# First version of a four-stage software-pipelined ViT tower (patch embedding, squared causal attention with RoPE, routed-LoRA attention) in raw Bass with hand-placed semaphores

A Trainium2 kernel in raw Bass, reviewed for correctness before it was run.

## The reference

~~~python
import numpy as np
import jax
import jax.numpy as jnp
def _softmax(x, axis=-1):
    return jax.nn.softmax(x, axis=axis)
def _gelu(x):
    return jax.nn.gelu(x, approximate=True)
def _silu(x):
    return jax.nn.silu(x)
def _sigmoid(x):
    return jax.nn.sigmoid(x)
def _layernorm(x, axis=-1, eps=1e-05):
    m = jnp.mean(x, axis=axis, keepdims=True)
    v = jnp.var(x, axis=axis, keepdims=True)
    return (x - m) / jnp.sqrt(v + eps)
def _scatter_add(tgt, idx, src, axis=0):
    return tgt.at[idx].add(src)
def _segment_sum(src, seg, n):
    return jax.ops.segment_sum(src, seg, n)
kernel_name = 'mk_vit_tower_d1_tok_img768_r4_277655'
def setup_inputs(seed: int=0):
    np.random.seed(seed)
    _w = jnp.asarray
    def _rec_inputs():
        import jax
        import jax.numpy as jnp
        _rk = jax.random.key(seed)
        x = -0.000356955 + 1 * jax.random.normal(jax.random.fold_in(_rk, 1), (64, 3, 96, 96), jnp.float32)
        return x
    x = _rec_inputs()
    def _L0_tok_setup():
        import jax, jax.numpy as jnp
        import numpy as np
        IMAGE_SIZE = 224
        PATCH = 16
        HIDDEN = 192
        C = 3
        key = jax.random.key(seed)
        k1, k2, k3 = jax.random.split(key, 3)
        img = jax.random.normal(k1, (128, C, IMAGE_SIZE, IMAGE_SIZE), dtype=jnp.float32)
        d_in = C * PATCH * PATCH
        bound = 1.0 / np.sqrt(d_in)
        W = jax.random.uniform(k2, (HIDDEN, d_in), jnp.float32, -bound, bound)
        b = jax.random.uniform(k3, (HIDDEN,), jnp.float32, -bound, bound)
        return {'img': img, 'W': W, 'b': b}
    _L0_tok_all = _L0_tok_setup()
    _L0_tok_in = {k: v for k, v in _L0_tok_all.items() if k in ('W', 'b')}
    del _L0_tok_all
    def _L0_attn_setup():
        import jax, jax.numpy as jnp
        import numpy as np
        D_MODEL = 192
        N_HEAD = 12
        D_HEAD = D_MODEL // N_HEAD
        N_CTX = 512
        ROPE_BASE = float(N_CTX)
        SCALE = 1
        EPS = 1e-06
        def _rope_tables(seq_len):
            inv_freq = 1.0 / ROPE_BASE ** (jnp.arange(0, D_HEAD, 2, dtype=jnp.float32) / D_HEAD)
            t = jnp.arange(seq_len, dtype=jnp.float32)
            freqs = jnp.outer(t, inv_freq)
            return (jnp.cos(freqs), jnp.sin(freqs))
        def _rmsnorm(x, g):
            return x * jax.lax.rsqrt(jnp.mean(x * x, axis=-1, keepdims=True) + EPS) * g
        def _apply_rope(x, cos, sin):
            d = D_HEAD // 2
            x1, x2 = (x[..., :d], x[..., d:])
            c = cos[None, :, None, :]
            s = sin[None, :, None, :]
            return jnp.concatenate([x1 * c + x2 * s, -x1 * s + x2 * c], axis=-1)
        key = jax.random.key(seed)
        ks = jax.random.split(key, 10)
        sd = 1.0 / np.sqrt(D_MODEL)
        x = jax.random.normal(ks[0], (2, N_CTX, D_MODEL), jnp.float32)
        Wq = jax.random.uniform(ks[1], (D_MODEL, D_MODEL), jnp.float32, -sd, sd)
        bq = jax.random.uniform(ks[2], (D_MODEL,), jnp.float32, -sd, sd)
        Wk = jax.random.uniform(ks[3], (D_MODEL, D_MODEL), jnp.float32, -sd, sd)
        bk = jax.random.uniform(ks[4], (D_MODEL,), jnp.float32, -sd, sd)
        Wv = jax.random.uniform(ks[5], (D_MODEL, D_MODEL), jnp.float32, -sd, sd)
        bv = jax.random.uniform(ks[6], (D_MODEL,), jnp.float32, -sd, sd)
        Wo = jax.random.uniform(ks[7], (D_MODEL, D_MODEL), jnp.float32, -sd, sd)
        g = 1.0 + 0.1 * jax.random.normal(ks[8], (D_HEAD,), jnp.float32)
        return {'x': x, 'Wq': Wq, 'bq': bq, 'Wk': Wk, 'bk': bk, 'Wv': Wv, 'bv': bv, 'Wo': Wo, 'g': g}
    _L0_attn_all = _L0_attn_setup()
    _L0_attn_in = {k: v for k, v in _L0_attn_all.items() if k in ('Wq', 'bq', 'Wk', 'bk', 'Wv', 'bv', 'Wo', 'g')}
    del _L0_attn_all
    def _L0_ffn_setup():
        import jax, jax.numpy as jnp
        import numpy as np
        DIM = 192
        NUM_HEADS = 12
        HEAD_DIM = DIM // NUM_HEADS
        SCALE = HEAD_DIM ** (-0.5)
        NUM_EXPERTS = 8
        RANK = 16
        ALPHA = 32
        TOPK = 2
        SCALING = ALPHA / RANK
        B, S = (8, 256)
        key = jax.random.key(seed)
        ks = jax.random.split(key, 12)
        d, e, r = (DIM, NUM_EXPERTS, RANK)
        inp = {'x': jax.random.normal(ks[0], (B, S, d), jnp.float32), 'Wg': jax.random.normal(ks[1], (e, d), jnp.float32) * 0.02, 'bg': jax.random.normal(ks[2], (e,), jnp.float32) * 0.02, 'Wqkv': jax.random.normal(ks[3], (3 * d, d), jnp.float32) * 0.02, 'bqkv': jax.random.normal(ks[4], (3 * d,), jnp.float32) * 0.02, 'Wproj': jax.random.normal(ks[5], (d, d), jnp.float32) * 0.02, 'bproj': jax.random.normal(ks[6], (d,), jnp.float32) * 0.02, 'A': jax.random.normal(ks[7], (e, r, d), jnp.float32) * 0.05, 'ba': jax.random.normal(ks[8], (e, r), jnp.float32) * 0.02, 'Bm': jax.random.normal(ks[9], (e, 3 * d, r), jnp.float32) * 0.05, 'bb': jax.random.normal(ks[10], (e, 3 * d), jnp.float32) * 0.02}
        return inp
    _L0_ffn_all = _L0_ffn_setup()
    _L0_ffn_in = {k: v for k, v in _L0_ffn_all.items() if k in ('Wg', 'bg', 'Wqkv', 'bqkv', 'Wproj', 'bproj', 'A', 'ba', 'Bm', 'bb')}
    del _L0_ffn_all
    return {'x': x, 'L0_tok_W': _L0_tok_in['W'], 'L0_tok_b': _L0_tok_in['b'], 'L0_attn_Wq': _L0_attn_in['Wq'], 'L0_attn_bq': _L0_attn_in['bq'], 'L0_attn_Wk': _L0_attn_in['Wk'], 'L0_attn_bk': _L0_attn_in['bk'], 'L0_attn_Wv': _L0_attn_in['Wv'], 'L0_attn_bv': _L0_attn_in['bv'], 'L0_attn_Wo': _L0_attn_in['Wo'], 'L0_attn_g': _L0_attn_in['g'], 'L0_ffn_Wg': _L0_ffn_in['Wg'], 'L0_ffn_bg': _L0_ffn_in['bg'], 'L0_ffn_Wqkv': _L0_ffn_in['Wqkv'], 'L0_ffn_bqkv': _L0_ffn_in['bqkv'], 'L0_ffn_Wproj': _L0_ffn_in['Wproj'], 'L0_ffn_bproj': _L0_ffn_in['bproj'], 'L0_ffn_A': _L0_ffn_in['A'], 'L0_ffn_ba': _L0_ffn_in['ba'], 'L0_ffn_Bm': _L0_ffn_in['Bm'], 'L0_ffn_bb': _L0_ffn_in['bb']}
def reference(x, L0_tok_W, L0_tok_b, L0_attn_Wq, L0_attn_bq, L0_attn_Wk, L0_attn_bk, L0_attn_Wv, L0_attn_bv, L0_attn_Wo, L0_attn_g, L0_ffn_Wg, L0_ffn_bg, L0_ffn_Wqkv, L0_ffn_bqkv, L0_ffn_Wproj, L0_ffn_bproj, L0_ffn_A, L0_ffn_ba, L0_ffn_Bm, L0_ffn_bb):
    import jax
    import jax.numpy as jnp
    def _L0_tok_ref(img, W, b):
        import jax, jax.numpy as jnp
        import numpy as np
        IMAGE_SIZE = 224
        PATCH = 16
        HIDDEN = 192
        C = 3
        B, Cc, H, Wd = img.shape
        hp, wp = (H // PATCH, W // PATCH if False else Wd // PATCH)
        hp = H // PATCH
        x = img.reshape(B, Cc, hp, PATCH, wp, PATCH)
        x = x.transpose(0, 2, 4, 1, 3, 5)
        x = x.reshape(B, hp * wp, Cc * PATCH * PATCH)
        return jnp.einsum('bld,hd->blh', x, W) + b
    def _L0_attn_ref(x, Wq, bq, Wk, bk, Wv, bv, Wo, g):
        import jax, jax.numpy as jnp
        import numpy as np
        D_MODEL = 192
        N_HEAD = 12
        D_HEAD = D_MODEL // N_HEAD
        N_CTX = 512
        ROPE_BASE = float(N_CTX)
        SCALE = 1
        EPS = 1e-06
        def _rope_tables(seq_len):
            inv_freq = 1.0 / ROPE_BASE ** (jnp.arange(0, D_HEAD, 2, dtype=jnp.float32) / D_HEAD)
            t = jnp.arange(seq_len, dtype=jnp.float32)
            freqs = jnp.outer(t, inv_freq)
            return (jnp.cos(freqs), jnp.sin(freqs))
        def _rmsnorm(x, g):
            return x * jax.lax.rsqrt(jnp.mean(x * x, axis=-1, keepdims=True) + EPS) * g
        def _apply_rope(x, cos, sin):
            d = D_HEAD // 2
            x1, x2 = (x[..., :d], x[..., d:])
            c = cos[None, :, None, :]
            s = sin[None, :, None, :]
            return jnp.concatenate([x1 * c + x2 * s, -x1 * s + x2 * c], axis=-1)
        B, S, _ = x.shape
        q = (x @ Wq.T + bq).reshape(B, S, N_HEAD, D_HEAD)
        k = (x @ Wk.T + bk).reshape(B, S, N_HEAD, D_HEAD)
        v = (x @ Wv.T + bv).reshape(B, S, N_HEAD, D_HEAD)
        cos, sin = _rope_tables(S)
        q = _apply_rope(_rmsnorm(q, g), cos, sin)
        k = _apply_rope(_rmsnorm(k, g), cos, sin)
        scores = jnp.einsum('bqhd,bkhd->bhqk', q, k)
        causal = jnp.tril(jnp.ones((S, S), dtype=x.dtype))
        pattern = jnp.square(scores / D_HEAD) * causal
        z = jnp.einsum('bhqk,bkhd->bqhd', pattern, v).reshape(B, S, D_MODEL)
        return z @ Wo.T * SCALE
    def _L0_ffn_ref(x, Wg, bg, Wqkv, bqkv, Wproj, bproj, A, ba, Bm, bb):
        import jax, jax.numpy as jnp
        import numpy as np
        DIM = 192
        NUM_HEADS = 12
        HEAD_DIM = DIM // NUM_HEADS
        SCALE = HEAD_DIM ** (-0.5)
        NUM_EXPERTS = 8
        RANK = 16
        ALPHA = 32
        TOPK = 2
        SCALING = ALPHA / RANK
        B, S = (8, 256)
        b, s, d = x.shape
        t = b * s
        xf = x.reshape(t, d)
        probs = jax.nn.softmax(xf @ Wg.T + bg, axis=-1)
        top_w, top_idx = jax.lax.top_k(probs, TOPK)
        combine = jnp.zeros((t, NUM_EXPERTS), x.dtype).at[jnp.arange(t)[:, None], top_idx].add(top_w)
        h = jnp.einsum('td,erd->ter', xf, A) + ba
        hw = h * combine[:, :, None]
        delta = jnp.einsum('ter,eor->to', hw, Bm) + combine @ bb
        delta = delta * SCALING
        qkv = xf @ Wqkv.T + bqkv + delta
        qkv = qkv.reshape(b, s, 3, NUM_HEADS, HEAD_DIM)
        qkv = jnp.transpose(qkv, (2, 0, 3, 1, 4))
        q, k, v = (qkv[0], qkv[1], qkv[2])
        attn = jax.nn.softmax(jnp.einsum('bhsd,bhtd->bhst', q, k) * SCALE, axis=-1)
        out = jnp.einsum('bhst,bhtd->bhsd', attn, v)
        out = jnp.transpose(out, (0, 2, 1, 3)).reshape(b, s, d)
        return out @ Wproj.T + bproj
    h = _L0_tok_ref(x, L0_tok_W, L0_tok_b)
    h = h + _L0_attn_ref(_layernorm(h, axis=-1), L0_attn_Wq, L0_attn_bq, L0_attn_Wk, L0_attn_bk, L0_attn_Wv, L0_attn_bv, L0_attn_Wo, L0_attn_g)
    h = h + _L0_ffn_ref(_layernorm(h, axis=-1), L0_ffn_Wg, L0_ffn_bg, L0_ffn_Wqkv, L0_ffn_bqkv, L0_ffn_Wproj, L0_ffn_bproj, L0_ffn_A, L0_ffn_ba, L0_ffn_Bm, L0_ffn_bb)
    return h
_drawn_inputs = setup_inputs
def setup_inputs(seed=0):
    import zlib
    import numpy as np
    out = dict(_drawn_inputs(seed))
    spreads = {}
    factors = {'L0_attn_bq': 2.869,
     'L0_attn_bk': 2.908,
     'L0_ffn_Wg': 8.0,
     'L0_ffn_bg': 8.0,
     'L0_ffn_bqkv': 6.944,
     'L0_ffn_A': 8.0,
     'L0_ffn_ba': 8.0,
     'L0_ffn_Bm': 8.0,
     'L0_ffn_bb': 8.0,
     'L0_ffn_bproj': 8.0}
    for name, (base, spread) in spreads.items():
        noise = np.random.default_rng([zlib.crc32(name.encode()), seed]).standard_normal(out[name].shape)
        drawn = base * np.exp(spread * noise) if base else spread * noise
        out[name] = jnp.asarray(drawn.astype(out[name].dtype))
    for name, factor in factors.items():
        out[name] = (out[name] * factor).astype(out[name].dtype)
    return out
~~~

## The kernel

A first version; none has passed the check yet.

The kernel packs three 36-token images into a 108-row tile and runs 22 tiles through four stages, so that each step works on tile n's embedding, n-1's first attention, n-2's routing and projection, and n-3's softmax attention. Each engine unrolls a prologue, runs a two-step loop and drains, and `Step.wait` turns a stage and a lag into a semaphore count. Heads are permuted on the host so that each score round uses one 32-row strip of the PE array. Image separation comes from the keep mask in block one and from three extra contraction rows in block two.

~~~python
import concourse.bass as bass
from concourse import mybir
from contextlib import ExitStack
def vit_tower(nc, x_tiles, w_tok, b_tok, w_qkv1, w_o1, g_rows, rope_rows, causal_keep,
              w_gate, w_qkv2, w_lora, w_proj, b_proj, image_rows, identity, out):
    fp32 = mybir.dt.float32
    ALU = mybir.AluOpType
    ACT = mybir.ActivationFunctionType
    AX = mybir.AxisListType
    TILES, P, CK, T = x_tiles.shape
    D = w_tok.shape[2]
    H = 12
    DH = D // H
    HALF = DH // 2
    D2 = D - P
    HG = 3
    HPG = H // HG
    SLOT = P // HPG
    ROUNDS = HPG
    HR = HG
    E = 8
    R = w_lora.shape[0]
    RANK = R // E
    KX = DH + 3
    LN_EPS = 1e-5
    RMS_EPS = 1e-6
    LORA_SCALE = 2.0
    SM_SCALE = DH ** -0.5
    STAGES = 4
    with ExitStack() as ctx:
        def sb(name, shape):
            return ctx.enter_context(nc.sbuf_tensor(name, shape, fp32))
        def bank(name):
            return ctx.enter_context(nc.psum_tensor(name, [P, 512], fp32))
        def sem(name):
            return ctx.enter_context(nc.semaphore(name))
        tok_w = sb("tok_w", [P, CK, D])
        tok_b = sb("tok_b", [T, D])
        qkv1_w0 = sb("qkv1_w0", [P, 3 * D])
        qkv1_w1 = sb("qkv1_w1", [D2 + 1, 3 * D])
        o1_w0 = sb("o1_w0", [P, D])
        o1_w1 = sb("o1_w1", [D2, D])
        gate_w0 = sb("gate_w0", [P, R + E])
        gate_w1 = sb("gate_w1", [D2 + 1, R + E])
        qkv2_w0 = sb("qkv2_w0", [P, 3 * D])
        qkv2_w1 = sb("qkv2_w1", [D2 + 1 + E, 3 * D])
        lora_w = sb("lora_w", [R, 3 * D])
        proj_w0 = sb("proj_w0", [P, D])
        proj_w1 = sb("proj_w1", [D2, D])
        proj_b = sb("proj_b", [T, D])
        ident = sb("ident", [P, P])
        keep = sb("keep", [T, T])
        g_sb = sb("g_sb", [T, 2 * DH])
        rope_sb = sb("rope_sb", [T, 2 * DH])
        rope = sb("rope", [T, 2 * DH])
        minus_half = sb("minus_half", [T, 2 * H])
        x_sb = [sb(f"x_sb{i}", [P, CK, T]) for i in range(2)]
        out_sb = [sb(f"out_sb{i}", [T, D]) for i in range(2)]
        h0 = [sb(f"h0_{i}", [T, D]) for i in range(2)]
        qk1 = [sb(f"qk1_{i}", [T, 2 * H, DH]) for i in range(2)]
        v1 = [sb(f"v1_{i}", [T, D]) for i in range(2)]
        h1 = [sb(f"h1_{i}", [T, D]) for i in range(2)]
        h1b = [sb(f"h1b_{i}", [T, D]) for i in range(2)]
        v2 = [sb(f"v2_{i}", [T, H, DH + 1]) for i in range(2)]
        stat0 = sb("stat0", [T, 6])
        mv0 = sb("mv0", [T, 2])
        var0 = sb("var0", [T, 1])
        rstd0 = sb("rstd0", [T, 1])
        xn = sb("xn", [T, 2 * P])
        xnT = sb("xnT", [P, 2, T])
        sq = sb("sq", [T, 2 * H, DH])
        ss = sb("ss", [T, 2 * H])
        ms = sb("ms", [T, 2 * H])
        rms = sb("rms", [T, 2 * H])
        qkn = sb("qkn", [T, 2 * H, DH])
        own = sb("own", [T, 2 * H, DH])
        other = sb("other", [T, 2 * H, DH])
        slot1 = sb("slot1", [T, 2 * H, SLOT])
        qk1T = sb("qk1T", [P, 2, HG, T])
        pat = sb("pat", [T, H, T])
        z1 = sb("z1", [T, D])
        z1T = sb("z1T", [P, 2, T])
        stat1 = sb("stat1", [T, 6])
        mv1 = sb("mv1", [T, 2])
        var1 = sb("var1", [T, 1])
        rstd1 = sb("rstd1", [T, 1])
        xc = sb("xc", [T, 2 * P])
        x2T = sb("x2T", [P, 2, T])
        nmax = sb("nmax", [T, 1])
        ex = sb("ex", [T, 2 * E])
        exsum = sb("exsum", [T, 1])
        rsum = sb("rsum", [T, 1])
        lora_scale = sb("lora_scale", [T, 1])
        top = sb("top", [T, E])
        top2 = sb("top2", [T, E])
        rest = sb("rest", [T, 2 * E])
        picked = sb("picked", [T, E])
        hw = sb("hw", [T, E, RANK])
        catT = sb("catT", [P, 2, T])
        slot2 = sb("slot2", [T, 2 * H, SLOT])
        qk2T = sb("qk2T", [P, 2, HG, T])
        smax = sb("smax", [T, H])
        prob = sb("prob", [T, H, T])
        probT = sb("probT", [T, H, T])
        rden = sb("rden", [T, H])
        z2 = sb("z2", [T, H, DH])
        z2T = sb("z2T", [P, 2, T])
        banks = [bank(f"bank{i}") for i in range(8)]
        ps_tok = banks[0][0:T, 0:D]
        ps_xnT = banks[0][:, D:D + 2 * T]
        ps_qk1 = banks[2][0:T, 0:2 * D]
        ps_gate = banks[2][0:T, 0:R + E]
        ps_qk2 = banks[2][0:T, 0:2 * D]
        ps_v1 = banks[1][0:T, 0:D]
        ps_x2T = banks[1][:, D:D + 2 * T]
        ps_v2 = banks[7][0:T, 0:D]
        ps_slot1T = [banks[3][:, 0:HG * T], banks[4][:, 0:HG * T]]
        ps_s1 = [banks[3 + i % 2][0:T, 0:HR * T] for i in range(ROUNDS)]
        ps_z1 = banks[4][0:T, 0:D]
        ps_z1T = banks[4][:, D:D + 2 * T]
        ps_y1 = banks[3][0:T, 0:D]
        ps_slot2T = [banks[5][:, 0:HG * T], banks[6][:, 0:HG * T]]
        ps_s2 = [banks[5 + i % 2][0:T, 0:HR * T] for i in range(ROUNDS)]
        ps_pT = [banks[7 - i % 2][0:T, 0:HR * T] for i in range(ROUNDS)]
        ps_z2 = banks[6][0:T, 0:H * (DH + 1)]
        ps_z2T = banks[6][:, 256:256 + 2 * T]
        ps_y2 = banks[5][0:T, 0:D]
        weights_in = sem("weights_in")
        consts_in = sem("consts_in")
        slots_in = sem("slots_in")
        zeros_set = sem("zeros_set")
        fills_set = sem("fills_set")
        rope_set = sem("rope_set")
        x_in = [sem(f"x_in{i}") for i in range(2)]
        out_stored = sem("out_stored")
        tok_done = sem("tok_done")
        h0_set = sem("h0_set")
        stat0_set = sem("stat0_set")
        mv0_set = sem("mv0_set")
        var0_set = sem("var0_set")
        rstd0_set = sem("rstd0_set")
        xn_set = sem("xn_set")
        xnT_done = sem("xnT_done")
        xnT_copied = sem("xnT_copied")
        qk1_done = sem("qk1_done")
        v1_done = sem("v1_done")
        qk1_copied = sem("qk1_copied")
        v1_copied = sem("v1_copied")
        sq_set = sem("sq_set")
        ss_set = sem("ss_set")
        ms_set = sem("ms_set")
        rms_set = sem("rms_set")
        qkn_set = sem("qkn_set")
        own_set = sem("own_set")
        other_set = sem("other_set")
        slot1_set = sem("slot1_set")
        slot1T_done = [sem(f"slot1T_done{i}") for i in range(2)]
        slot1T_copied = [sem(f"slot1T_copied{i}") for i in range(2)]
        s1_done = [sem(f"s1_done{i}") for i in range(ROUNDS)]
        square_set = [sem(f"square_set{i}") for i in range(ROUNDS)]
        pat_set = [sem(f"pat_set{i}") for i in range(ROUNDS)]
        z1_done = sem("z1_done")
        z1_copied = sem("z1_copied")
        z1T_done = sem("z1T_done")
        z1T_copied = sem("z1T_copied")
        y1_done = sem("y1_done")
        h1_set = sem("h1_set")
        h1b_set = sem("h1b_set")
        stat1_set = sem("stat1_set")
        mv1_set = sem("mv1_set")
        var1_set = sem("var1_set")
        rstd1_set = sem("rstd1_set")
        xc_set = sem("xc_set")
        x2T_done = sem("x2T_done")
        x2T_copied = sem("x2T_copied")
        gate_done = sem("gate_done")
        nmax_set = sem("nmax_set")
        ex_set = sem("ex_set")
        rsum_set = sem("rsum_set")
        scale_set = sem("scale_set")
        top_set = sem("top_set")
        top2_set = sem("top2_set")
        rest_set = sem("rest_set")
        picked_set = sem("picked_set")
        combine_set = sem("combine_set")
        hw_set = sem("hw_set")
        catT_done = sem("catT_done")
        catT_copied = sem("catT_copied")
        qk2_done = sem("qk2_done")
        v2_done = sem("v2_done")
        slot2_set = sem("slot2_set")
        v2_copied = sem("v2_copied")
        slot2T_done = [sem(f"slot2T_done{i}") for i in range(2)]
        slot2T_copied = [sem(f"slot2T_copied{i}") for i in range(2)]
        s2_done = [sem(f"s2_done{i}") for i in range(ROUNDS)]
        smax_set = [sem(f"smax_set{i}") for i in range(ROUNDS)]
        shift_set = [sem(f"shift_set{i}") for i in range(ROUNDS)]
        prob_set = [sem(f"prob_set{i}") for i in range(ROUNDS)]
        pT_done = [sem(f"pT_done{i}") for i in range(ROUNDS)]
        pT_copied = [sem(f"pT_copied{i}") for i in range(ROUNDS)]
        z2_done = sem("z2_done")
        rden_set = sem("rden_set")
        z2_set = sem("z2_set")
        z2T_done = sem("z2T_done")
        z2T_copied = sem("z2T_copied")
        y2_done = sem("y2_done")
        out_set = sem("out_set")
        WEIGHTS = 13
        CONSTS = 5
        class Step:
            def __init__(self, eng, n, parity):
                self.eng, self.n, self.parity = eng, n, parity
                self.fixed = isinstance(n, int)
            def works(self, stage):
                return not self.fixed or 0 <= self.n - stage < TILES
            def par(self, stage):
                return (self.parity + stage) % 2
            def wait(self, sem, stage, back=0, unit=1):
                count = self.n - stage + 1 - back
                if self.fixed:
                    count = min(count, TILES)
                if not self.fixed or count > 0:
                    self.eng.wait_ge(sem, count * unit if unit > 1 else count)
            def wait_patches(self, x_in):
                k = self.parity
                self.eng.wait_ge(x_in[k], self.n * 8 + (16 - 8 * k))
        FIRST = STAGES
        STEPS = TILES + STAGES - 1
        def run(eng, step):
            for n in range(FIRST):
                step(Step(eng, n, n % 2))
            with eng.Fori(FIRST, TILES, 2) as n:
                step(Step(eng, n, 0))
                step(Step(eng, n + 1, 1))
            for n in range(TILES, STEPS):
                step(Step(eng, n, n % 2))
        block = ctx.enter_context(nc.Block())
        @block.sync
        def _(sp):
            sp.dma_start(tok_w[:, :, :], w_tok).then_inc(weights_in, 16)
            for dst, src in ((tok_b, b_tok.broadcast_to([T, D])), (ident, identity)):
                sp.dma_start(dst[:, :], src).then_inc(consts_in, 16)
            sp.dma_start(x_sb[0][:, :, :], x_tiles[0]).then_inc(x_in[0], 16)
            for dst, src in ((qkv1_w0, w_qkv1[0:P]), (qkv1_w1, w_qkv1[P:D + 1])):
                sp.dma_start(dst[:, :], src).then_inc(weights_in, 16)
            sp.dma_start(x_sb[1][:, :, :], x_tiles[1]).then_inc(x_in[1], 16)
            for dst, src in ((o1_w0, w_o1[0:P]), (o1_w1, w_o1[P:D]), (gate_w0, w_gate[0:P]),
                             (gate_w1, w_gate[P:D + 1]), (qkv2_w0, w_qkv2[0:P]),
                             (qkv2_w1, w_qkv2[P:D + 1 + E]), (lora_w, w_lora),
                             (proj_w0, w_proj[0:P]), (proj_w1, w_proj[P:D]),
                             (proj_b, b_proj.broadcast_to([T, D]))):
                sp.dma_start(dst[:, :], src).then_inc(weights_in, 16)
            x_pairs = x_tiles.rearrange("(m k) p c t -> m k p c t", k=2)
            out_pairs = out.rearrange("(m k) t d -> m k t d", k=2)
            def load(m, k):
                sp.wait_ge(tok_done, 2 * m + (k - 1))
                sp.dma_start(x_sb[k][:, :, :], x_pairs[m, k]).then_inc(x_in[k], 16)
            def store(m, k):
                sp.wait_ge(out_set, 2 * m + (k + 1))
                sp.dma_start(out_pairs[m, k], out_sb[k][:, :]).then_inc(out_stored, 16)
            load(1, 0)
            load(1, 1)
            with sp.Fori(FIRST // 2, TILES // 2) as m:
                for k in range(2):
                    load(m, k)
                    store(m - STAGES // 2, k)
            for t in range(TILES - STAGES, TILES):
                store(t // 2, t % 2)
            sp.wait_ge(out_stored, 16 * TILES)
        @block.tensor
        def _(pe):
            def transpose(dst, src):
                n = src.shape[0]
                return nc.tensor.transpose(dst, src, ident[0:n, 0:n])
            def tokens(s):
                s.wait_patches(x_in)
                s.wait(xnT_copied, 0, 1)
                for c in range(CK):
                    mm = nc.tensor.matmul(ps_tok, x_sb[s.par(0)][:, c, :], tok_w[:, c, :],
                                          start=(c == 0), stop=(c == CK - 1))
                mm.then_inc(tok_done, 1)
            def turn_xn(s):
                s.wait(xn_set, 0)
                for c in range(2):
                    mm = transpose(ps_xnT[:, c * T:(c + 1) * T], xn[:, c * P:(c + 1) * P])
                mm.then_inc(xnT_done, 1)
            def project1(s):
                s.wait(xnT_copied, 0)
                s.wait(slot2_set, 2, 1)
                s.wait(hw_set, 2)
                for sem_, dst, c0, c1 in ((qk1_done, ps_qk1, 0, 2 * D), (v1_done, ps_v1, 2 * D, 3 * D)):
                    nc.tensor.matmul(dst, xnT[:, 0, :], qkv1_w0[:, c0:c1], start=True, stop=False)
                    nc.tensor.matmul(dst, xnT[0:D2 + 1, 1, :], qkv1_w1[:, c0:c1],
                                     start=False, stop=True).then_inc(sem_, 1)
            def turn_slot1(s, i):
                if i == 0:
                    s.wait(slot1_set, 1)
                    s.wait(h1_set, 1, 1)
                else:
                    s.wait(z1T_copied, 1, 1)
                for g in range(HG):
                    src = slot1[:, i * H + g * HPG:i * H + (g + 1) * HPG, :].rearrange("t h d -> t (h d)")
                    mm = transpose(ps_slot1T[i][:, g * T:(g + 1) * T], src)
                mm.then_inc(slot1T_done[i], 1)
            def scores1(s, i):
                s.wait(slot1T_copied[0], 1)
                s.wait(slot1T_copied[1], 1)
                if i >= 2:
                    s.wait(square_set[i - 2], 1)
                r = slice(i * SLOT, i * SLOT + DH)
                for g in range(HR):
                    mm = nc.tensor.matmul(ps_s1[i][:, g * T:(g + 1) * T], qk1T[r, 1, g, :],
                                          qk1T[r, 0, g, :], start=True, stop=True)
                mm.then_inc(s1_done[i], 1)
            def values1(s):
                s.wait(square_set[3], 1)
                for i in range(ROUNDS):
                    s.wait(pat_set[i], 1)
                    for h in range(i * HR, (i + 1) * HR):
                        mm = nc.tensor.matmul(ps_z1[:, h * DH:(h + 1) * DH], pat[:, h, :],
                                              v1[s.par(1)][:, h * DH:(h + 1) * DH],
                                              start=True, stop=True)
                mm.then_inc(z1_done, 1)
            def turn_z1(s):
                s.wait(z1_copied, 1)
                transpose(ps_z1T[:, 0:T], z1[:, 0:P])
                transpose(ps_z1T[0:D2, T:2 * T], z1[:, P:D]).then_inc(z1T_done, 1)
            def output1(s):
                s.wait(z1T_copied, 1)
                s.wait(square_set[2], 1)
                nc.tensor.matmul(ps_y1, z1T[:, 0, :], o1_w0[:, :], start=True, stop=False)
                nc.tensor.matmul(ps_y1, z1T[0:D2, 1, :], o1_w1[:, :],
                                 start=False, stop=True).then_inc(y1_done, 1)
            def turn_x2(s):
                s.wait(xc_set, 2)
                s.wait(catT_copied, 2, 1)
                s.wait(v1_copied, 1)
                for c in range(2):
                    mm = transpose(ps_x2T[:, c * T:(c + 1) * T], xc[:, c * P:(c + 1) * P])
                mm.then_inc(x2T_done, 1)
            def gate(s):
                s.wait(x2T_copied, 2)
                s.wait(slot2_set, 2, 1)
                s.wait(qk1_copied, 1)
                nc.tensor.matmul(ps_gate, x2T[:, 0, :], gate_w0[:, :], start=True, stop=False)
                nc.tensor.matmul(ps_gate, x2T[0:D2 + 1, 1, :], gate_w1[:, :],
                                 start=False, stop=True).then_inc(gate_done, 1)
            def turn_cat(s):
                s.wait(combine_set, 2)
                s.wait(hw_set, 2)
                s.wait(v1_copied, 0)
                transpose(ps_x2T[:, 0:T], xc[:, P:2 * P])
                transpose(ps_x2T[:, T:2 * T], hw[:, :, :].rearrange("t e r -> t (e r)"))\
                    .then_inc(catT_done, 1)
            def project2(s):
                s.wait(catT_copied, 2)
                s.wait(qk1_copied, 0)
                s.wait(pT_copied[2], 3)
                for sem_, dst, c0, c1 in ((qk2_done, ps_qk2, 0, 2 * D), (v2_done, ps_v2, 2 * D, 3 * D)):
                    nc.tensor.matmul(dst, x2T[:, 0, :], qkv2_w0[:, c0:c1], start=True, stop=False)
                    nc.tensor.matmul(dst, catT[0:D2 + 1 + E, 0, :], qkv2_w1[:, c0:c1],
                                     start=False, stop=False)
                    nc.tensor.matmul(dst, catT[:, 1, :], lora_w[:, c0:c1],
                                     start=False, stop=True).then_inc(sem_, 1)
            def turn_slot2(s, i):
                if i == 0:
                    s.wait(slot2_set, 3)
                    s.wait(out_set, 3, 1)
                else:
                    s.wait(z2T_copied, 3, 1)
                for g in range(HG):
                    src = slot2[:, i * H + g * HPG:i * H + (g + 1) * HPG, :].rearrange("t h d -> t (h d)")
                    mm = transpose(ps_slot2T[i][:, g * T:(g + 1) * T], src)
                mm.then_inc(slot2T_done[i], 1)
            def scores2(s, i):
                s.wait(slot2T_copied[0], 3)
                s.wait(slot2T_copied[1], 3)
                if i >= 2:
                    s.wait(shift_set[i - 2], 3)
                r = slice(i * SLOT, i * SLOT + KX)
                for g in range(HR):
                    mm = nc.tensor.matmul(ps_s2[i][:, g * T:(g + 1) * T], qk2T[r, 0, g, :],
                                          qk2T[r, 1, g, :], start=True, stop=True)
                mm.then_inc(s2_done[i], 1)
            def turn_prob(s, i):
                s.wait(prob_set[i], 3)
                if i == 0:
                    s.wait(v2_copied, 3)
                elif i == 1:
                    s.wait(shift_set[3], 3)
                else:
                    s.wait(pT_copied[i - 2], 3)
                for g in range(HR):
                    mm = transpose(ps_pT[i][:, g * T:(g + 1) * T], prob[:, i * HR + g, :])
                mm.then_inc(pT_done[i], 1)
            def values2(s):
                s.wait(pT_copied[3], 3)
                for i in range(ROUNDS):
                    s.wait(pT_copied[i], 3)
                    for h in range(i * HR, (i + 1) * HR):
                        mm = nc.tensor.matmul(ps_z2[:, h * (DH + 1):(h + 1) * (DH + 1)],
                                              probT[:, h, :], v2[s.par(3)][:, h, :],
                                              start=True, stop=True)
                mm.then_inc(z2_done, 1)
            def turn_z2(s):
                s.wait(z2_set, 3)
                z = z2[:, :, :].rearrange("t h d -> t (h d)")
                transpose(ps_z2T[:, 0:T], z[:, 0:P])
                transpose(ps_z2T[0:D2, T:2 * T], z[:, P:D]).then_inc(z2T_done, 1)
            def output2(s):
                s.wait(z2T_copied, 3)
                s.wait(shift_set[2], 3)
                nc.tensor.matmul(ps_y2, z2T[:, 0, :], proj_w0[:, :], start=True, stop=False)
                nc.tensor.matmul(ps_y2, z2T[0:D2, 1, :], proj_w1[:, :],
                                 start=False, stop=True).then_inc(y2_done, 1)
            def step(s):
                s0, s1, s2, s3 = (s.works(k) for k in range(STAGES))
                if s3: turn_slot2(s, 0); turn_slot2(s, 1)
                if s0: tokens(s)
                if s1: turn_slot1(s, 0); turn_slot1(s, 1)
                if s3: scores2(s, 0); scores2(s, 1)
                if s2: turn_x2(s)
                if s1: scores1(s, 0)
                if s0: turn_xn(s)
                if s1: scores1(s, 1)
                if s3: scores2(s, 2)
                if s2: gate(s)
                if s3: scores2(s, 3); turn_prob(s, 0)
                if s1: scores1(s, 2)
                if s3: turn_prob(s, 1)
                if s0: project1(s)
                if s1: scores1(s, 3)
                if s3: turn_prob(s, 2); turn_prob(s, 3)
                if s2: turn_cat(s)
                if s1: values1(s)
                if s3: values2(s)
                if s1: turn_z1(s)
                if s2: project2(s)
                if s3: turn_z2(s)
                if s1: output1(s)
                if s3: output2(s)
            pe.wait_ge(weights_in, 16 * WEIGHTS)
            pe.wait_ge(consts_in, 16 * CONSTS)
            run(pe, step)
        @block.scalar
        def _(act):
            copy = nc.scalar.copy
            def copy_xnT(s):
                s.wait(xnT_done, 0)
                copy(xnT[:, :, :], ps_xnT.rearrange("p (c t) -> p c t", c=2)).then_inc(xnT_copied, 1)
            def copy_qk1(s):
                s.wait(qk1_done, 0)
                s.wait(qkn_set, 0, 2)
                copy(qk1[s.par(0)][:, :, :].rearrange("t h d -> t (h d)"), ps_qk1).then_inc(qk1_copied, 1)
                s.wait(v1_done, 0)
                s.wait(z1_done, 0, 2)
                copy(v1[s.par(0)][:, :], ps_v1).then_inc(v1_copied, 1)
            def copy_slot1T(s, i):
                s.wait(slot1T_done[i], 1)
                copy(qk1T[:, i, :, :], ps_slot1T[i].rearrange("p (g t) -> p g t", g=HG))\
                    .then_inc(slot1T_copied[i], 1)
            def squares(s, g):
                s.wait(s1_done[g], 1)
                if g == 0:
                    s.wait(z1_done, 1, 1)
                nc.scalar.activation(pat[:, g * HR:(g + 1) * HR, :],
                                     ps_s1[g].rearrange("t (h k) -> t h k", h=HR),
                                     ACT.Square, scale=1.0 / DH).then_inc(square_set[g], 1)
            def copy_z1(s):
                s.wait(z1_done, 1)
                copy(z1[:, :], ps_z1).then_inc(z1_copied, 1)
            def copy_z1T(s):
                s.wait(z1T_done, 1)
                copy(z1T[:, 0, :], ps_z1T[:, 0:T])
                copy(z1T[0:D2, 1, :], ps_z1T[0:D2, T:2 * T]).then_inc(z1T_copied, 1)
            def copy_x2T(s):
                s.wait(x2T_done, 2)
                s.wait(qk2_done, 2, 1)
                s.wait(v2_done, 2, 1)
                copy(x2T[:, :, :], ps_x2T.rearrange("p (c t) -> p c t", c=2)).then_inc(x2T_copied, 1)
            def router_exp(s):
                s.wait(nmax_set, 2)
                s.wait(picked_set, 2, 1)
                nc.scalar.activation(ex[:, 0:E], ps_gate[:, R:R + E], ACT.Exp, bias=nmax[:, 0:1],
                                     accum_out=exsum[:, 0:1]).then_inc(ex_set, 1)
            def copy_catT(s):
                s.wait(catT_done, 2)
                copy(catT[:, :, :], ps_x2T.rearrange("p (c t) -> p c t", c=2)).then_inc(catT_copied, 1)
            def copy_qkv2(s):
                s.wait(qk2_done, 2)
                s.wait(slot2T_done[1], 3)
                copy(slot2[:, :, 0:DH], ps_qk2.rearrange("t (h d) -> t h d", d=DH)).then_inc(slot2_set, 1)
                s.wait(v2_done, 2)
                s.wait(z2_done, 2, 2)
                copy(v2[s.par(2)][:, :, 0:DH], ps_v2.rearrange("t (h d) -> t h d", d=DH))\
                    .then_inc(v2_copied, 1)
            def copy_slot2T(s, i):
                s.wait(slot2T_done[i], 3)
                copy(qk2T[:, i, :, :], ps_slot2T[i].rearrange("p (g t) -> p g t", g=HG))\
                    .then_inc(slot2T_copied[i], 1)
            def probs(s, g):
                s.wait(shift_set[g], 3)
                heads = prob[:, g * HR:(g + 1) * HR, :]
                nc.scalar.activation(heads, heads, ACT.Exp, scale=SM_SCALE).then_inc(prob_set[g], 1)
            def copy_probT(s, g):
                s.wait(pT_done[g], 3)
                if g == 0:
                    s.wait(z2_done, 3, 1)
                copy(probT[:, g * HR:(g + 1) * HR, :],
                     ps_pT[g].rearrange("t (h k) -> t h k", h=HR)).then_inc(pT_copied[g], 1)
            def copy_z2T(s):
                s.wait(z2T_done, 3)
                copy(z2T[:, 0, :], ps_z2T[:, 0:T])
                copy(z2T[0:D2, 1, :], ps_z2T[0:D2, T:2 * T]).then_inc(z2T_copied, 1)
            def step(s):
                s0, s1, s2, s3 = (s.works(k) for k in range(STAGES))
                if s3: copy_slot2T(s, 0); copy_slot2T(s, 1)
                if s1: copy_slot1T(s, 0); copy_slot1T(s, 1)
                if s2: copy_x2T(s)
                if s1: squares(s, 0)
                if s0: copy_xnT(s)
                if s1: squares(s, 1)
                if s3: probs(s, 0); probs(s, 1)
                if s2: router_exp(s)
                if s3: probs(s, 2)
                if s1: squares(s, 2)
                if s3: copy_probT(s, 0); probs(s, 3)
                if s0: copy_qk1(s)
                if s1: squares(s, 3)
                if s3: copy_probT(s, 2)
                if s2: copy_catT(s)
                if s1: copy_z1(s)
                if s1: copy_z1T(s)
                if s2: copy_qkv2(s)
                if s3: copy_z2T(s)
            act.dma_start(g_sb[:, :], g_rows.broadcast_to([T, 2 * DH])).then_inc(consts_in, 16)
            act.dma_start(rope_sb[:, :], rope_rows).then_inc(consts_in, 16)
            act.dma_start(keep[:, :], causal_keep).then_inc(consts_in, 16)
            for i in range(2):
                act.dma_start(slot2[:, i * H:(i + 1) * H, DH:SLOT], image_rows[:, i]).then_inc(slots_in, 16)
            act.wait_ge(slots_in, 16 * 2)
            run(act, step)
        @block.vector
        def _(dve):
            def embed(s):
                s.wait(tok_done, 0)
                s.wait(h1_set, 0, 2)
                s.wait(xn_set, 0, 1)
                nc.vector.tensor_tensor(h0[s.par(0)][:, :], ps_tok, tok_b[:, :], ALU.add).then_inc(h0_set, 1)
            def stats(s, stage, src, src_sem, stat, stat_sem):
                s.wait(src_sem, stage)
                nc.vector.bn_stats(stat[:, :], src[:, :]).then_inc(stat_sem, 1)
            def moments(mv, stat, mv_sem):
                nc.vector.bn_aggr(mv[:, :], stat[:, :]).then_inc(mv_sem, 1)
            def variance(s, stage, mv, mv_sem, var, var_sem):
                s.wait(mv_sem, stage)
                nc.vector.tensor_scalar(var[:, :], mv[:, 1:2], LN_EPS, None, ALU.add).then_inc(var_sem, 1)
            def normalize0(s):
                s.wait(rstd0_set, 0)
                s.wait(xnT_done, 0, 1)
                nc.vector.tensor_scalar(xn[:, 0:D], h0[s.par(0)][:, :], mv0[:, 0:1], rstd0[:, 0:1],
                                        ALU.subtract, ALU.mult).then_inc(xn_set, 1)
            def normalize1(s):
                s.wait(rstd1_set, 2)
                s.wait(catT_done, 2, 1)
                nc.vector.tensor_scalar(xc[:, 0:D], h1[s.par(2)][:, :], mv1[:, 0:1], rstd1[:, 0:1],
                                        ALU.subtract, ALU.mult).then_inc(xc_set, 1)
            def head_sums(s):
                s.wait(sq_set, 1)
                nc.vector.tensor_reduce(ss[:, :], sq[:, :, :], AX.X, ALU.add).then_inc(ss_set, 1)
                s.wait(ss_set, 1)
                nc.vector.tensor_scalar(ms[:, :], ss[:, :], 1.0 / DH, RMS_EPS, ALU.mult, ALU.add)\
                    .then_inc(ms_set, 1)
            def head_norm(s):
                s.wait(rms_set, 1)
                s.wait(own_set, 1, 1)
                nc.vector.tensor_tensor(qkn[:, :, :], qk1[s.par(1)][:, :, :],
                                        rms[:, :].unsqueeze(2).broadcast_to([T, 2 * H, DH]),
                                        ALU.mult).then_inc(qkn_set, 1)
            def rotate(s):
                s.wait(qkn_set, 1)
                s.wait(slot1_set, 1, 1)
                for i in range(2):
                    dst = slice(i * HALF, (i + 1) * HALF)
                    src = slice((1 - i) * HALF, (2 - i) * HALF)
                    table = rope[:, DH + i * HALF:DH + (i + 1) * HALF].unsqueeze(1)
                    op = nc.vector.tensor_tensor(other[:, :, dst], qkn[:, :, src],
                                                 table.broadcast_to([T, 2 * H, HALF]), ALU.mult)
                op.then_inc(other_set, 1)
                s.wait(other_set, 1)
                s.wait(own_set, 1)
                s.wait(slot1T_done[1], 1, 1)
                nc.vector.tensor_tensor(slot1[:, :, 0:DH], own[:, :, :], other[:, :, :], ALU.add)\
                    .then_inc(slot1_set, 1)
            def residual1(s):
                s.wait(y1_done, 1)
                s.wait(xc_set, 1, 2)
                s.wait(h1b_set, 1, 2)
                nc.vector.tensor_tensor(h1[s.par(1)][:, :], ps_y1, h0[s.par(1)][:, :], ALU.add)\
                    .then_inc(h1_set, 1)
            def router_max(s):
                s.wait(gate_done, 2)
                nc.vector.tensor_reduce(nmax[:, :], ps_gate[:, R:R + E], AX.X, ALU.max, negate=True)\
                    .then_inc(nmax_set, 1)
            def route(s):
                s.wait(ex_set, 2)
                nc.vector.reciprocal(rsum[:, :], exsum[:, :]).then_inc(rsum_set, 1)
                nc.vector.max(top[:, :], ex[:, 0:E]).then_inc(top_set, 1)
                s.wait(top_set, 2)
                nc.vector.tensor_copy(top2[:, 0:2], top[:, 0:2]).then_inc(top2_set, 1)
                s.wait(rsum_set, 2)
                s.wait(top2_set, 2)
                nc.vector.tensor_scalar(lora_scale[:, :], rsum[:, :], LORA_SCALE, None, ALU.mult)\
                    .then_inc(scale_set, 1)
                nc.vector.match_replace(rest[:, :], top2[:, :], ex[:, :], 0.0).then_inc(rest_set, 1)
                s.wait(rest_set, 2)
                nc.vector.tensor_tensor(picked[:, :], ex[:, 0:E], rest[:, 0:E], ALU.subtract)\
                    .then_inc(picked_set, 1)
                s.wait(picked_set, 2)
                s.wait(scale_set, 2)
                s.wait(x2T_done, 2)
                nc.vector.tensor_scalar(xc[:, D + 1:D + 1 + E], picked[:, :], lora_scale[:, 0:1], None,
                                        ALU.mult).then_inc(combine_set, 1)
                s.wait(combine_set, 2)
                nc.vector.tensor_tensor(
                    hw[:, :, :], ps_gate[:, 0:R].rearrange("t (e r) -> t e r", e=E),
                    xc[:, D + 1:D + 1 + E].unsqueeze(2).broadcast_to([T, E, RANK]),
                    ALU.mult).then_inc(hw_set, 1)
            def shift(s, g):
                s.wait(s2_done[g], 3)
                heads = slice(g * HR, (g + 1) * HR)
                scores = ps_s2[g].rearrange("t (h k) -> t h k", h=HR)
                nc.vector.tensor_reduce(smax[:, heads], scores, AX.X, ALU.max).then_inc(smax_set[g], 1)
                s.wait(smax_set[g], 3)
                s.wait(pT_done[g], 3, 1)
                nc.vector.tensor_tensor(prob[:, heads, :], scores,
                                        smax[:, heads].unsqueeze(2).broadcast_to([T, HR, T]),
                                        ALU.subtract).then_inc(shift_set[g], 1)
            def copy_probT(s, g):
                s.wait(pT_done[g], 3)
                nc.vector.tensor_copy(probT[:, g * HR:(g + 1) * HR, :],
                                      ps_pT[g].rearrange("t (h k) -> t h k", h=HR))\
                    .then_inc(pT_copied[g], 1)
            def divide(s):
                s.wait(z2_done, 3)
                z = ps_z2.rearrange("t (h d) -> t h d", d=DH + 1)
                nc.vector.reciprocal(rden[:, :], z[:, :, DH]).then_inc(rden_set, 1)
                s.wait(rden_set, 3)
                nc.vector.tensor_tensor(z2[:, :, :], z[:, :, 0:DH],
                                        rden[:, :].unsqueeze(2).broadcast_to([T, H, DH]),
                                        ALU.mult).then_inc(z2_set, 1)
            def residual2(s):
                s.wait(y2_done, 3)
                s.wait(h1b_set, 3)
                s.wait(out_stored, 3, 1, 16)
                nc.vector.tensor_tensor(out_sb[s.par(3)][:, :], ps_y2, h1b[s.par(3)][:, :], ALU.add)\
                    .then_inc(out_set, 1)
            def step(s):
                s0, s1, s2, s3 = (s.works(k) for k in range(STAGES))
                if s2:
                    stats(s, 2, h1[s.par(2)], h1_set, stat1, stat1_set)
                    s.wait(stat1_set, 2)
                if s0: embed(s)
                if s2: moments(mv1, stat1, mv1_set)
                if s0:
                    stats(s, 0, h0[s.par(0)], h0_set, stat0, stat0_set)
                    s.wait(stat0_set, 0)
                if s2: variance(s, 2, mv1, mv1_set, var1, var1_set)
                if s0:
                    moments(mv0, stat0, mv0_set)
                    variance(s, 0, mv0, mv0_set, var0, var0_set)
                if s2: normalize1(s)
                if s3: shift(s, 0)
                if s0: normalize0(s)
                if s3: shift(s, 1)
                if s3: shift(s, 2)
                if s2: router_max(s)
                if s3: shift(s, 3)
                if s2: route(s)
                if s3: copy_probT(s, 1); copy_probT(s, 3)
                if s3: divide(s)
                if s1: residual1(s)
                if s3: residual2(s)
                next_ = Step(s.eng, s.n + 1, 1 - s.parity)
                if not s.fixed or next_.works(1):
                    head_sums(next_); head_norm(next_); rotate(next_)
            dve.wait_ge(zeros_set, 4)
            nc.vector.memset(xn[:, D:D + 1], 1.0)
            nc.vector.memset(xc[:, D:D + 1], 1.0)
            nc.vector.memset(ex[:, E:2 * E], -1.0)
            nc.vector.memset(top2[:, :], -1.0)
            for i in range(2):
                nc.vector.memset(v2[i][:, :, DH:DH + 1], 1.0)
            dve.wait_ge(consts_in, 16 * CONSTS)
            nc.vector.tensor_tensor(rope[:, :], rope_sb[:, :], g_sb[:, :], ALU.mult).then_inc(rope_set, 1)
            dve.wait_ge(rope_set, 1)
            dve.wait_ge(weights_in, 16 * WEIGHTS)
            run(dve, step)
        @block.gpsimd
        def _(pool):
            def rstd0_(s):
                s.wait(var0_set, 0)
                s.wait(xn_set, 0, 1)
                nc.gpsimd.tensor_tensor(rstd0[:, :], var0[:, :], minus_half[:, 0:1], ALU.pow)\
                    .then_inc(rstd0_set, 1)
            def rstd1_(s):
                s.wait(var1_set, 2)
                s.wait(xc_set, 2, 1)
                nc.gpsimd.tensor_tensor(rstd1[:, :], var1[:, :], minus_half[:, 0:1], ALU.pow)\
                    .then_inc(rstd1_set, 1)
            def square_qk(s):
                s.wait(qk1_copied, 1)
                s.wait(ss_set, 1, 1)
                q = qk1[s.par(1)][:, :, :]
                nc.gpsimd.tensor_tensor(sq[:, :, :], q, q, ALU.mult).then_inc(sq_set, 1)
            def rms_(s):
                s.wait(ms_set, 1)
                s.wait(qkn_set, 1, 1)
                nc.gpsimd.tensor_tensor(rms[:, :], ms[:, :], minus_half[:, :], ALU.pow)\
                    .then_inc(rms_set, 1)
            def own_half(s):
                s.wait(qkn_set, 1)
                s.wait(slot1_set, 1, 1)
                nc.gpsimd.tensor_tensor(own[:, :, :], qkn[:, :, :],
                                        rope[:, 0:DH].unsqueeze(1).broadcast_to([T, 2 * H, DH]),
                                        ALU.mult).then_inc(own_set, 1)
            def mask(s, g):
                s.wait(square_set[g], 1)
                heads = pat[:, g * HR:(g + 1) * HR, :]
                nc.gpsimd.tensor_tensor(heads, heads, keep[:, :].unsqueeze(1).broadcast_to([T, HR, T]),
                                        ALU.mult).then_inc(pat_set[g], 1)
            def add_bias(s):
                s.wait(h1_set, 1)
                s.wait(out_set, 1, 2)
                nc.gpsimd.tensor_tensor(h1b[s.par(1)][:, :], h1[s.par(1)][:, :], proj_b[:, :], ALU.add)\
                    .then_inc(h1b_set, 1)
            def step(s):
                s0, s1, s2, s3 = (s.works(k) for k in range(STAGES))
                if s2: rstd1_(s)
                if s0: rstd0_(s)
                if s1: mask(s, 0); mask(s, 1); mask(s, 2); mask(s, 3)
                if s1: add_bias(s)
                next_ = Step(s.eng, s.n + 1, 1 - s.parity)
                if not s.fixed or next_.works(1):
                    square_qk(next_); rms_(next_); own_half(next_)
            for z in (xn, xc):
                nc.gpsimd.memset(z[:, :], 0.0).then_inc(zeros_set, 1)
            nc.gpsimd.memset(slot1[:, :, :], 0.0).then_inc(zeros_set, 1)
            nc.gpsimd.memset(minus_half[:, :], -0.5).then_inc(zeros_set, 1)
            pool.wait_ge(zeros_set, 4)
            pool.wait_ge(rope_set, 1)
            pool.wait_ge(weights_in, 16 * WEIGHTS)
            run(pool, step)
def kernel(**inputs):
    import numpy as np
    import concourse.bacc as bacc
    from concourse.bass_utils import run_bass_kernel_spmd
    IMG, C, SIDE, PATCH, PER_TILE = 64, 3, 96, 16, 3
    H, DH, D, BASE = 12, 16, 192, 512.0
    N = SIDE // PATCH
    S = N * N
    TILES = -(-IMG // PER_TILE)
    T = PER_TILE * S
    x = np.asarray(inputs["x"])
    starts = [min(PER_TILE * t, IMG - PER_TILE) for t in range(TILES)]
    xt = x.reshape(IMG, C, N, PATCH, N, PATCH).transpose(1, 3, 5, 0, 2, 4).reshape(-1, 128, IMG, S)
    x_tiles = np.stack([xt[:, :, a:a + PER_TILE] for a in starts])
    x_tiles = x_tiles.transpose(0, 2, 1, 3, 4).reshape(TILES, 128, -1, T)
    g = {n: np.asarray(a) for n, a in inputs.items() if n != "x"}
    def strips(a):
        return a.reshape(4, 3, DH, -1).transpose(1, 0, 2, 3).reshape(a.shape)
    for c in "qk":
        for n in ("L0_attn_W", "L0_attn_b"):
            g[n + c] = strips(g[n + c])
    def strips_qkv(a):
        return np.concatenate([strips(a[:D]), strips(a[D:2 * D]), a[2 * D:]], 0)
    g["L0_ffn_Wqkv"] = strips_qkv(g["L0_ffn_Wqkv"])
    g["L0_ffn_bqkv"] = strips_qkv(g["L0_ffn_bqkv"])
    g["L0_ffn_bb"] = np.stack([strips_qkv(a) for a in g["L0_ffn_bb"]])
    g["L0_ffn_Bm"] = np.stack([strips_qkv(a) for a in g["L0_ffn_Bm"]])
    row = lambda n: g[n].reshape(1, -1)
    w_tok = g["L0_tok_W"].T.reshape(-1, 128, D).transpose(1, 0, 2)
    w_qkv1 = np.concatenate([np.concatenate([g["L0_attn_W" + c].T for c in "qkv"], 1),
                             np.concatenate([row("L0_attn_b" + c) for c in "qkv"], 1)], 0)
    a = g["L0_ffn_A"].reshape(-1, D)
    w_gate = np.concatenate([np.concatenate([a.T, g["L0_ffn_Wg"].T], 1),
                             np.concatenate([row("L0_ffn_ba"), row("L0_ffn_bg")], 1)], 0)
    w_qkv2 = np.concatenate([g["L0_ffn_Wqkv"].T, row("L0_ffn_bqkv"), g["L0_ffn_bb"]], 0)
    w_lora = g["L0_ffn_Bm"].transpose(0, 2, 1).reshape(-1, 3 * D)
    gain = g["L0_attn_g"]
    g_rows = np.concatenate([gain, gain[DH // 2:], gain[:DH // 2]]).reshape(1, -1)
    inv = (1.0 / BASE ** (np.arange(0, DH, 2, dtype=np.float32) / DH)).astype(np.float32)
    at = np.arange(T)
    freqs = np.outer((at % S).astype(np.float32), inv).astype(np.float32)
    cos, sin = np.cos(freqs), np.sin(freqs)
    rope_rows = np.concatenate([cos, cos, sin, -sin], 1).astype(np.float32)
    same = (at[:, None] // S) == (at[None, :] // S)
    causal_keep = (same & (at[:, None] <= at[None, :])).astype(np.float32)
    image = (at[:, None] // S == np.arange(PER_TILE)[None, :]).astype(np.float32)
    image_rows = np.zeros((T, 2, H, 32 - DH), np.float32)
    image_rows[:, 0, :, 0:PER_TILE] = image[:, None, :]
    image_rows[:, 1, :, 0:PER_TILE] = (1.0 - image[:, None, :]) * np.float32(-1e30)
    identity = np.eye(128, dtype=np.float32)
    nc = bacc.Bacc("TRN2", target_bir_lowering=False, num_devices=1)
    arrays = dict(x_tiles=x_tiles, w_tok=w_tok, b_tok=row("L0_tok_b"), w_qkv1=w_qkv1,
                  w_o1=g["L0_attn_Wo"].T, g_rows=g_rows, rope_rows=rope_rows,
                  causal_keep=causal_keep, w_gate=w_gate, w_qkv2=w_qkv2, w_lora=w_lora,
                  w_proj=g["L0_ffn_Wproj"].T, b_proj=row("L0_ffn_bproj"),
                  image_rows=image_rows, identity=identity)
    arrays = {n: np.ascontiguousarray(v) for n, v in arrays.items()}
    args = {n: nc.dram_tensor("in_" + n, v.shape, mybir.dt.from_np(v.dtype), kind="ExternalInput").ap()
            for n, v in arrays.items()}
    args["out"] = nc.dram_tensor("out_h", (TILES, T, D), mybir.dt.float32, kind="ExternalOutput").ap()
    vit_tower(nc, **args)
    r = run_bass_kernel_spmd(nc, [{"in_" + n: v for n, v in arrays.items()}], core_ids=[0])
    h = r.results[0]["out_h"].reshape(TILES, PER_TILE, S, D)
    own = PER_TILE * (TILES - 1) - starts[-1]
    return np.concatenate([h[:-1].reshape(-1, S, D), h[-1, own:]], 0)
~~~

## The check

The check is the build for the chip, then a run in the instruction-level simulator with its race detector on. The run must end, and the outputs must be finite and agree with the reference within bounds. The ways it can end:

A. it passes
B. a data race: two accesses to the same memory (SBUF, PSUM or DRAM) that nothing orders, a PSUM bank conflict among them
C. a semaphore race: a wait that different increments can meet, or an increment or clear that is not ordered with a wait and can change what the wait sees
D. deadlock or hang: instructions wait on each other for ever, whether the build finds the cycle, the simulator stops, or the run times out
E. NaN or inf turns up in an output or on the way
F. wrong values: finite, but they differ from the reference by more than the check allows
G. a read of memory that was never written or still holds another tile's data, or an access out of bounds
H. the build refuses the kernel: no space, an operand or instruction that the hardware rules do not allow, or a check of the builder such as low-precision accumulation
I. the chip stops the program with an error

## The review, before the run

Steps are n = 0..24. Stage k handles tile n-k, and `wait(sem, stage, back)` asks for n-stage+1-back.

**Loop edges.** The loop covers n = 4..21, where every stage holds a real tile. The `next_` step at n = 21 handles tile 21 and asks for at most 22. Fixed drain steps are capped by `min(count, TILES)`. Parity `(parity + stage) % 2` matches the tile number.

**DMA counts.**
- `weights_in` has 13 DMAs and `consts_in` 5 (two SP, three ACT). Both are waited only at their totals.
- `x_in[k]` asks for 16(m+1), and each reload waits for `tok_done` of tile t-2, so one load per semaphore is in flight.
- `out_stored` is shared by both output buffers, but `s.wait(out_stored, 3, 1, 16)` requires every earlier store. Only one store is ever in flight.

**PSUM banks.**
- Bank 0: `tokens` waits for `xnT_copied` of the previous tile. `turn_xn` waits for `xn_set`, which follows the DVE read.
- Bank 1: the order is x2T, v1, catT. `turn_x2` waits for `catT_copied` and `v1_copied`. `project1` follows `xnT_copied`, which ACT signals after `copy_x2T`. `turn_cat` waits for `v1_copied`.
- Bank 2: the order is gate, qk1, qk2. `router_exp` waits for `nmax_set`, so ACT and DVE do not read together. `project1` waits for `hw_set`, `project2` for `qk1_copied`, `gate` for `slot2_set`. At n = 1, where the `hw_set` and `slot2_set` waits vanish, `xnT_copied` of tile 1 follows tile 0's qk1 and v1 copies on ACT.
- Banks 3 and 4: `h1_set`, `slot1T_copied`, `square_set[i-2]`, `square_set[2]`, `square_set[3]`, `z1_copied` and `z1T_copied` close each reuse.
- Banks 5 to 7: `out_set`, `slot2T_copied`, `shift_set`, `pT_copied`, `z2_set`, `z2T_copied` and `v2_copied` do the same.
- Accumulation groups sharing a bank never interleave. The per-head `start=True` matmuls clear only written-bits, as the Trainium skill's PSUM page states.

**SBUF reuse.** `h1` and `h1b` are double-buffered. `add_bias` waits for `out_set` two tiles back, and `residual1` for `xc_set` and `h1b_set` two back. The single-buffered `xn`, `xc`, `slot1`, `slot2`, `prob` and `probT` each wait for their reader or follow it in PE order. Dependent DVE pairs have their own waits (`smax_set`, `top2_set`, `combine_set`, `other_set`).

**Deadlock.** Walking one step across PE, ACT, DVE and Pool, every wait names something earlier in the partners' order. The tight chain is `turn_prob(1)` on `shift_set[3]`, behind `router_max`, behind `gate`, which PE issues earlier. SP's `store` cannot block a load that the awaited step needs.

**Layout and numerics.** `strips` puts head 3i+g at position 4g+i, and round i reads strip i of group g into index 3i+g, the original head. The keep mask is key by query, matching K as the stationary operand. RoPE signs and the swapped gains agree with the reference. Cross-image scores are near -1e30 and finite, and exp takes them to 0. The router pads `ex` and `top2` with -1, so only the two largest real values are replaced. The last tile starts at image 61 and keeps index 2.

**Uninitialised reads.** `xn`, `xc` and `slot1` are zeroed, and `image_rows` fills columns 16..31 of `slot2`. The upper half of `z1T[:, 1]` is never read. The DVE fills carry no semaphore (`fills_set` is unused), but the later `rope_set` wait covers them.

**Least trust.** Builder acceptance is the open point: `ALU.pow` in a GpSimd `tensor_tensor`, and score operands starting at partition 96 with K = 16 or 19. The skill's TensorE page allows a start at 96. After that comes ordering that relies on in-order completion on one engine.

Chances: A 0.66, B 0.08, C 0.03, D 0.04, E 0.02, F 0.05, G 0.02, H 0.09, I 0.01.

Forecast: A

## The result

The version passed the check.

## Why

The build, the simulator run and the race detector all accepted this version. No earlier try and no run with a part left out is shown, so the reasons below come from reading the code, and every named slip is not run.

**Counts.** `count = self.n - stage + 1 - back` gives a stage's tile number plus one, less the lag, so one formula serves all 25 steps. The drain steps need `count = min(count, TILES)`. Without it the head parts stay safe, but a drain wait could ask for more than 22 increments and never return.

**Reloaded patches.** `wait_patches` asks for `self.n * 8 + (16 - 8 * k)`. That is 16 for tiles 0 and 1, 32 for tiles 2 and 3, and 48 for tile 4. Each buffer gets 11 loads, and `sp.wait_ge(tok_done, 2 * m + (k - 1))` holds a load until the tile two earlier has been read.

**Bank 2** carries gate, qk1 and qk2 in turn.
- DVE's `router_max` reads it first, and ACT's exp waits for `nmax_set`.
- DVE's `hw` product runs behind `ex_set`.
- `project1` waits for `s.wait(hw_set, 2)`, and `project2` for `s.wait(qk1_copied, 0)`. Dropping the `hw_set` wait would let qk1 overwrite LoRA activations that DVE still needs.

**Bank 6** carries slot2T[1], two score rounds, two probability transposes, z2 and z2T. The chain is `z2T_copied` of the previous tile, `slot2T_copied`, `shift_set[1]`, `shift_set[3]`, `pT_copied[1]`, `pT_copied[3]`, `z2_set`. z2 ends at column 204 and z2T starts at 256.

**probT.** Only ACT's round 0 has `s.wait(z2_done, 3, 1)`. DVE's rounds 1 and 3 have no such line, but DVE waited for the previous tile's `z2_done` in `divide`.

**First steps.** `values1` never waits for `v1_copied` itself. In later steps `turn_x2` does it on PE. At n = 1 there is no stage 2, so tile 0's `v1` rests on ACT order: `copy_qk1` in step 0 precedes the `square_set` increments in step 1. The overwrite of bank 1 by tile 1's `ps_v1` rests in the same way on `xnT_copied`. Moving the `v1` copy to another engine could open both, depending on where that engine issues it.

**Progress.** On PE, `gate` precedes `scores2(s, 3)` and `turn_prob(s, 1)`. On DVE, `router_max` precedes `shift(s, 3)`. So `turn_prob(1)` waits for work whose own needs PE has already issued. `gate` placed after `turn_prob(1)` would close a cycle.

**Values.** `strips` puts old head 3i+g at position 4g+i, and round i writes index 3i+g, so V and the output weights keep their order. The first block's score matmul gives key rows and query columns, matching `at[:, None] <= at[None, :]`. In the second block a pair from different images gets -1e30 from three finite contraction rows, and exp turns it into 0. The padding of -1 in `top2` can match only padding in `ex`, because exp results are not negative.

The pass settles that GpSimd `ALU.pow` and operands starting at partition 96 are accepted. It does not show which order the detector used for a pair covered twice, nor how much margin the values had.

## On a chip

No chip run is shown, and nothing shown gives the accuracy of GpSimd `pow`.

## The review in hindsight

The forecast was right. It rested on walking banks 0 to 2 through their users in turn, listing the closing waits for banks 3 to 7, and the 25-step count of `n-stage+1-back` and its cap.

It was also right to look at n = 1, where lagged waits drop out, instead of only at the steady loop. It found there that `xnT_copied` of tile 1 stands in for the missing waits on banks 1 and 2.

One gap is real, though harmless. The review counts the first-step case only for PSUM. `values1` reads the SBUF buffer `v1` with no `v1_copied` wait of its own, and at n = 1 `turn_x2`, which supplies that wait later, does not run. The order comes from ACT issuing `copy_qk1` before the next step's `squares`. The closing remark about "ordering that relies on in-order completion on one engine" covers the kind of risk but lists no places.

The probT line, "each wait for their reader or follow it in PE order", holds: each round's `pT_done` follows the previous tile's `values2` in PE order, and DVE's rounds are also covered by its own earlier `z2_done` wait in `divide`.

The main doubt, builder acceptance of `pow` and of a start at partition 96, was a fair open point that the result closed.

## What to carry to other kernels

In a software pipeline with hand-placed semaphores, check the first and last steps separately, because waits borrowed from another stage vanish where that stage does not run. For each PSUM bank, write out every user in program order and name the wait at each handover, including two readers on different engines. Where a buffer's reader has no wait of its own, find the earlier wait on the same engine or the producer's order that covers it (for DMAs, completion is not FIFO per issuing engine), and treat that order as part of the design when moving work between engines.
